# A change to a kernel

A Trainium2 kernel in Tile for eight cores. Each change is traced through the code before it is run; then its result is given, and at the end why.

## The inputs

From the reference program:

~~~python
kernel_name = 'mk_hybrid_d1_jaxref_r4_d764dd'
~~~

The reference program's inputs, by name, type and shape, before any split over the cores:

~~~text
L0_attn_a_x: bfloat16 [2, 2048, 256]
L0_attn_a_W_qkv: bfloat16 [256, 768]
L0_attn_a_b_qkv: bfloat16 [768]
L0_attn_a_ln_w: bfloat16 [256]
L0_attn_a_ln_b: bfloat16 [256]
L0_attn_b_W_q: bfloat16 [256, 256]
L0_attn_b_b_q: bfloat16 [256]
L0_attn_b_W_k: bfloat16 [256, 256]
L0_attn_b_b_k: bfloat16 [256]
L0_attn_b_W_v: bfloat16 [256, 256]
L0_attn_b_b_v: bfloat16 [256]
L0_attn_b_W_o: bfloat16 [256, 256]
L0_attn_b_b_o: bfloat16 [256]
L0_ffn_Wg: bfloat16 [256, 8]
L0_ffn_bg: bfloat16 [8]
L0_ffn_W1: bfloat16 [8, 256, 512]
L0_ffn_b1: bfloat16 [8, 512]
L0_ffn_W2: bfloat16 [8, 512, 256]
L0_ffn_b2: bfloat16 [8, 256]
~~~

## The kernel

This version passes the check below.

~~~python
import ml_dtypes
import numpy as np
import concourse.bass as bass
import concourse.tile as tile
from concourse import mybir
BF = mybir.dt.bfloat16
F32 = mybir.dt.float32
U32 = mybir.dt.uint32
ALU = mybir.AluOpType
ACTF = mybir.ActivationFunctionType
AX = mybir.AxisListType
T = 2048
D = 256
C = 256
E = 8
H = 512
def input_shard_spec():
    return {}
def _tables():
    a = np.arange(128)[:, None]
    b = np.arange(128)[None, :]
    band = ((b >= a - 64) & (b <= a - 1)).astype(np.float32) / 128.0
    tri = np.zeros((128, 128), np.float32)
    tri[:64, :64] = (b >= a)[:64, :64] / 128.0
    ident = np.eye(128, dtype=np.float32)
    blk = (a // 16 == b // 16).astype(np.float32)
    blk17 = np.repeat((a // 16 == np.arange(8)[None, :]).astype(np.float32), 17, axis=1)
    shared = np.concatenate([ident, band, tri, blk, blk17], axis=1).astype(ml_dtypes.bfloat16)
    first = band.copy()
    first[:64] = 0.0
    mask0 = np.stack([first] + [band] * 7)
    n = np.arange(8)[:, None] * C + np.arange(C)[None, :]
    dec = np.exp(-n.astype(np.float64) / T)
    decp = np.ascontiguousarray(dec.reshape(8, 2, 128).transpose(0, 2, 1)).astype(np.float32)
    decp = np.concatenate([decp, (1e-6 / decp.astype(np.float64)).astype(np.float32)], axis=2)
    iota = np.tile(np.arange(8, dtype=np.float32)[None, None, :], (8, 128, 1))
    mine = np.concatenate([decp, iota, mask0.astype(np.float32)], axis=2)
    return shared, np.ascontiguousarray(mine)
def kernel(tc, ins, outs):
    nc = tc.nc
    x = ins["L0_attn_a_x"]
    out = outs[0]
    shared_np, mine_np = _tables()
    shared_d = nc.inline_tensor(shared_np, name="c_shared")
    mine_d = nc.inline_tensor(mine_np, name="c_mine")
    from contextlib import ExitStack
    with ExitStack() as st:
        cp = st.enter_context(tc.sbuf_pool(name="const", bufs=1))
        wp = st.enter_context(tc.sbuf_pool(name="work", bufs=2))
        hp = st.enter_context(tc.sbuf_pool(name="hid", bufs=9))
        ps_h = st.enter_context(tc.psum_pool(name="psh", bufs=2))
        ps_o = st.enter_context(tc.psum_pool(name="pso", bufs=2))
        ps_m = st.enter_context(tc.psum_pool(name="psm", bufs=4))
        nc.scalar.preload_act_table_set("gelu_and_others")
        pid = nc.sync.partition_id()
        row0 = pid * C
        haloff = ((pid + 7) % 8) * C + 192
        xs = [cp.tile([128, 2, D], BF, name=f"xs{b}") for b in range(2)]
        halo = cp.tile([128, D], BF, name="halo")
        wqkv = cp.tile([128, 2, 768], BF, name="wqkv")
        shared = cp.tile([128, 648], BF, name="shared")
        mine = cp.tile([128, 140], F32, name="mine")
        dec, iota, mask0 = mine[:, 0:4], mine[:, 4:12], mine[:, 12:140]
        browa = cp.tile([6, 128], BF, name="browa")
        brow = cp.tile([34, 128], BF, name="brow")
        wg = cp.tile([128, 2, E], BF, name="wg")
        w1 = cp.tile([128, E, 2, H], BF, name="w1")
        w2 = cp.tile([128, E, 4, D], BF, name="w2")
        b2 = cp.tile([8, D], BF, name="b2")
        wraw = cp.tile([128, 4, 2, D], BF, name="wraw")
        bkr = cp.tile([1, D], BF, name="bkr")
        lnw = cp.tile([128, D], BF, name="lnw")
        lnb = cp.tile([128, D], BF, name="lnb")
        bva = cp.tile([1, D], BF, name="bva")
        bvb = cp.tile([128, D], BF, name="bvb")
        bob = cp.tile([128, D], BF, name="bob")
        bgb = cp.tile([128, E], BF, name="bgb")
        def bcast(name, n, lo=0):
            return ins[name][:].unsqueeze(0)[:, lo : lo + n].broadcast_to([128, n])
        nc.scalar.dma_start(out=shared[:], in_=shared_d[:, :])
        nc.scalar.dma_start(out=browa[0:6, :], in_=ins["L0_attn_a_b_qkv"].rearrange("(j p) -> j p", p=128))
        nc.scalar.dma_start(out=wqkv[:], in_=ins["L0_attn_a_W_qkv"].rearrange("(k p) n -> p k n", p=128))
        nc.scalar.dma_start(out=brow[0:32, :], in_=ins["L0_ffn_b1"].rearrange("e (j p) -> (e j) p", p=128))
        nc.scalar.dma_start(out=brow[32:34, :], in_=ins["L0_attn_b_b_q"].rearrange("(j p) -> j p", p=128))
        nc.gpsimd.dma_start(out=bva[:], in_=ins["L0_attn_a_b_qkv"][512:768].unsqueeze(0))
        nc.gpsimd.dma_start(out=lnb[:], in_=bcast("L0_attn_a_ln_b", D))
        nc.gpsimd.dma_start(out=lnw[:], in_=bcast("L0_attn_a_ln_w", D))
        for b in range(2):
            nc.sync.dma_start(
                out=xs[b][:], in_=x[b, bass.ds(row0, C), :].rearrange("(n p) d -> p n d", p=128)
            )
            nc.sync.dma_start(out=halo[64 * b : 64 * b + 64, :], in_=x[b, bass.ds(haloff, 64), :])
        nc.sync.dma_start(out=mine[:], in_=mine_d[bass.ds(pid, 1), :, :].rearrange("o p f -> p (o f)"))
        nc.sync.dma_start(out=wg[:], in_=ins["L0_ffn_Wg"].rearrange("(k p) e -> p k e", p=128))
        nc.sync.dma_start(out=bgb[:], in_=bcast("L0_ffn_bg", E))
        for e in range(0, E, 2):
            nc.sync.dma_start(
                out=w1[:, e : e + 2], in_=ins["L0_ffn_W1"][e : e + 2].rearrange("e (k p) h -> p e k h", p=128)
            )
            if e == 0:
                nc.sync.dma_start(out=b2[:], in_=ins["L0_ffn_b2"][:, :])
            nc.sync.dma_start(
                out=w2[:, e : e + 2], in_=ins["L0_ffn_W2"][e : e + 2].rearrange("e (k p) d -> p e k d", p=128)
            )
        nc.sync.dma_start(out=bvb[:], in_=bcast("L0_attn_b_b_v", D))
        nc.sync.dma_start(out=bob[:], in_=bcast("L0_attn_b_b_o", D))
        nc.sync.dma_start(out=bkr[:], in_=ins["L0_attn_b_b_k"][:].unsqueeze(0))
        for i, nm in enumerate("qkvo"):
            nc.sync.dma_start(
                out=wraw[:, i], in_=ins["L0_attn_b_W_" + nm].rearrange("(o p) c -> p o c", p=128)
            )
        ident = shared[:, 0:128]
        band = shared[:, 128:256]
        tri = shared[0:64, 256:320]
        blk = shared[:, 384:512]
        blk17 = shared[:, 512:648]
        ones = cp.tile([1, 128], BF, name="ones")
        nc.vector.memset(ones[:], 1.0)
        warm = cp.tile([128, 256], BF, name="warm")
        nc.vector.memset(warm[:], 0.0)
        sBs = [cp.tile([64, 128], BF, name=f"sB{i}") for i in range(2)]
        for sb in sBs:
            nc.gpsimd.memset(sb[:], 0.0)
        mhalf = cp.tile([128, 2], F32, name="mhalf")
        nc.vector.memset(mhalf[:], -0.5)
        bvd = cp.tile([128, 2, D], F32, name="bvd")
        def warm_up(n):
            pw = ps_h.tile([128, 256], F32, name="pwarm", tag="ph")
            for i in range(n):
                nc.tensor.matmul(pw[:], warm[:, 0:128], warm[:], start=True, stop=True)
        bqk = cp.tile([128, 6], F32, name="bqk")
        bcol = cp.tile([128, 34], F32, name="bcol")
        def bias_cols(dst, src, n):
            pt = ps_m.tile([128, n], BF, name="pt_b", tag="m")
            nc.tensor.transpose(pt[:], src[:], ident[0:n, 0:n])
            nc.vector.tensor_copy(dst[:], pt[:])
        wT = cp.tile([128, 4, 2, D], BF, name="wT")
        def weight_T():
            for i in range(4):
                pt = ps_m.tile([128, 2, D], BF, name="pt_w", tag="m")
                for k in range(2):
                    for o in range(2):
                        nc.tensor.transpose(
                            pt[:, k, 128 * o : 128 * o + 128], wraw[:, i, o, 128 * k : 128 * k + 128], ident
                        )
                nc.scalar.copy(wT[:, i], pt[:])
                yield
        def evac(eng, dst, src):
            if eng == "act":
                nc.scalar.copy(dst, src)
            else:
                nc.vector.tensor_copy(dst, src)
        def ln_stats(srcs, tag):
            n = len(srcs)
            mv = wp.tile([128, n, 2], F32, name="mv", tag="mv" + tag)
            rs = wp.tile([128, n], F32, name="rs", tag="rs" + tag)
            bs = wp.tile([128, n, 6], F32, name="bs", tag="bs" + tag)
            for i, s in enumerate(srcs):
                nc.vector.bn_stats(bs[:, i], s)
            for i in range(n):
                nc.vector.bn_aggr(mv[:, i], bs[:, i])
            nc.vector.tensor_scalar_add(rs[:], mv[:, :, 1], 1e-5)
            nc.gpsimd.tensor_tensor(rs[:], rs[:], mhalf[:, 0:n], ALU.pow)
            return mv, rs
        def normalize(dst, src, mv, rs, i):
            nc.vector.tensor_scalar(dst, src, mv[:, i, 0:1], rs[:, i : i + 1], ALU.subtract, ALU.mult)
        xnT = cp.tile([128, 2, 2, 320], BF, name="xnT")
        def halo_ln():
            mv, rs = ln_stats([halo[:]], "h")
            yield
            hn = wp.tile([128, D], BF, name="hn")
            normalize(hn[:], halo[:], mv, rs, 0)
            yield
            pt = ps_m.tile([128, 2, 128], BF, name="pt_h", tag="m")
            for k in range(2):
                nc.tensor.transpose(pt[:, k], hn[:, 128 * k : 128 * k + 128], ident)
            nc.scalar.copy(xnT[:, :, :, 0:64], pt[:].rearrange("p k (b t) -> p k b t", b=2))
            yield
        def transpose2(tile, dst, eng):
            if eng == "both":
                pts = [ps_m.tile([128, 2, 128], BF, name="pt_x", tag="m") for k in range(2)]
                for n in range(2):
                    for k in range(2):
                        nc.tensor.transpose(pts[k][:, n], tile(n, k), ident)
                nc.vector.tensor_copy(dst[:, 0], pts[0][:].rearrange("p n t -> p (n t)"))
                nc.scalar.copy(dst[:, 1], pts[1][:].rearrange("p n t -> p (n t)"))
            else:
                pt = ps_m.tile([128, 2, 2, 128], BF, name="pt_x", tag="m")
                for n in range(2):
                    for k in range(2):
                        nc.tensor.transpose(pt[:, k, n], tile(n, k), ident)
                evac(eng, dst, pt[:].rearrange("p k n t -> p k (n t)"))
        def ln_T(srcs, dst, tag, eng):
            mv, rs = ln_stats(srcs, tag)
            yield
            xns = []
            for n in range(2):
                xn = wp.tile([128, D], BF, name="xn", tag=f"xn{n}{tag}")
                normalize(xn[:], srcs[n], mv, rs, n)
                xns.append(xn)
            yield
            transpose2(lambda n, k: xns[n][:, 128 * k : 128 * k + 128], dst, eng)
            yield
        x1 = [cp.tile([128, 2, D], F32, name=f"x1_{b}") for b in range(2)]
        def attn_a(b, eng):
            yield from ln_T(
                [xs[b][:, n] for n in range(2)], xnT[:, :, b, 64:320], "a", "both" if b == 0 else "act"
            )
            qT = wp.tile([128, 2, C], BF, name="qT")
            kT = wp.tile([128, 2, 320], BF, name="kT")
            for j in range(2):
                pq = ps_m.tile([128, C], F32, name="pq", tag="m")
                for k in range(2):
                    nc.tensor.matmul(
                        pq[:], wqkv[:, k, 128 * j : 128 * j + 128], xnT[:, k, b, 64:320],
                        start=(k == 0), stop=(k == 1),
                    )
                nc.scalar.activation(qT[:, j], pq[:], ACTF.Identity, bias=bqk[:, j : j + 1])
                pk = ps_m.tile([128, 320], F32, name="pk", tag="m")
                for k in range(2):
                    nc.tensor.matmul(
                        pk[:], wqkv[:, k, 256 + 128 * j : 384 + 128 * j], xnT[:, k, b, :],
                        start=(k == 0), stop=(k == 1),
                    )
                if eng == "act":
                    nc.scalar.activation(kT[:, j], pk[:], ACTF.Identity, bias=bqk[:, 2 + j : 3 + j])
                else:
                    nc.vector.tensor_scalar_add(kT[:, j], pk[:], bqk[:, 2 + j : 3 + j])
            yield
            v = wp.tile([128, 3, D], BF, name="v")
            for n in range(3):
                m = 128 if n < 2 else 64
                pv = ps_m.tile([128, D], F32, name="pv", tag="m")
                for k in range(2):
                    nc.tensor.matmul(
                        pv[0:m], xnT[:, k, b, 128 * n : 128 * n + m], wqkv[:, k, 512:768],
                        start=(k == 0), stop=False,
                    )
                nc.tensor.matmul(pv[0:m], ones[:, 0:m], bva[:], start=False, stop=True)
                nc.scalar.copy(v[0:m, n], pv[0:m])
            yield
            xlb = wp.tile([128, 2, D], F32, name="xlb")
            for n in range(2):
                nc.gpsimd.tensor_tensor(xlb[:, n], xs[b][:, n], lnb[:], ALU.add)
            sAs = []
            for n in range(2):
                sc = ps_m.tile([128, 192], F32, name="sc", tag="m")
                for k in range(2):
                    nc.tensor.matmul(
                        sc[:, 0:128], kT[:, k, 128 * n : 128 * n + 128], qT[:, k, 128 * n : 128 * n + 128],
                        start=(k == 0), stop=(k == 1),
                    )
                for k in range(2):
                    nc.tensor.matmul(
                        sc[0:64, 128:192], kT[:, k, 128 * n + 128 : 128 * n + 192],
                        qT[:, k, 128 * n + 64 : 128 * n + 128], start=(k == 0), stop=(k == 1),
                    )
                sA = wp.tile([128, 128], BF, name="sA", tag=f"sA{n}")
                sAs.append(sA)
                nc.vector.tensor_tensor(sA[:], sc[:, 0:128], mask0 if n == 0 else band, ALU.mult)
                nc.vector.tensor_tensor(sBs[n][:, 64:128], sc[0:64, 128:192], tri, ALU.mult)
            yield
            pos = []
            for n in range(2):
                po = ps_m.tile([128, D], F32, name="po", tag="m")
                nc.tensor.matmul(po[:], sAs[n][:], v[:, n], start=True, stop=False)
                nc.tensor.matmul(po[:], sBs[n][:], v[0:64, n + 1], start=False, stop=True)
                pos.append(po)
            yield
            mv, rs = ln_stats([po[:] for po in pos], "o")
            ts = []
            for n in range(2):
                t = wp.tile([128, D], F32, name="t_o", tag=f"t_o{n}")
                nc.vector.scalar_tensor_tensor(t[:], pos[n][:], mv[:, n, 0:1], lnw[:], ALU.subtract, ALU.mult)
                ts.append(t)
            yield
            for n in range(2):
                nc.vector.scalar_tensor_tensor(
                    x1[b][:, n], ts[n][:], rs[:, n : n + 1], xlb[:, n], ALU.mult, ALU.add
                )
            yield
        class Ffn:
            def __init__(self, src, dst):
                self.src, self.dst, self.h, self.open = src, dst, {}, []
                self.xT = wp.tile([128, 2, C], BF, name="xT")
                self.G = wp.tile([128, 2, 8], F32, name="G")
                self.acc = wp.tile([128, 2, D], F32, name="acc")
            def pre(self, eng):
                xT, G = self.xT, self.G
                yield from ln_T(self.src, xT[:], "f", eng)
                pl = ps_m.tile([128, 2, 8], F32, name="pl", tag="m")
                for n in range(2):
                    for k in range(2):
                        nc.tensor.matmul(
                            pl[:, n], xT[:, k, 128 * n : 128 * n + 128], wg[:, k], start=(k == 0), stop=(k == 1)
                        )
                lg = wp.tile([128, 2, 8], F32, name="lg")
                nc.vector.tensor_tensor(lg[:], pl[:], bgb[:].unsqueeze(1).broadcast_to([128, 2, 8]), ALU.add)
                top = wp.tile([128, 2, 8], F32, name="top")
                idx = wp.tile([128, 2, 8], U32, name="idx")
                d = wp.tile([128, 2, 8], F32, name="d")
                for n in range(2):
                    nc.vector.max(top[:, n], lg[:, n])
                nc.vector.tensor_tensor(d[:], top[:], top[:, :, 0:1].broadcast_to([128, 2, 8]), ALU.subtract)
                th = wp.tile([128, 2, 8], F32, name="th")
                nc.scalar.activation(th[:], d[:], ACTF.Tanh, scale=0.1)
                for n in range(2):
                    nc.vector.max_index(idx[:, n], top[:, n], lg[:, n])
                idf = wp.tile([128, 2, 2], F32, name="idf")
                nc.vector.tensor_copy(idf[:], idx[:, :, 0:2])
                yield
                eq = wp.tile([128, 2, 2, 8], F32, name="eq")
                nc.vector.tensor_tensor(
                    eq[:], iota.unsqueeze(1).unsqueeze(1).broadcast_to([128, 2, 2, 8]),
                    idf[:].unsqueeze(3).broadcast_to([128, 2, 2, 8]), ALU.is_equal,
                )
                ex = wp.tile([128, 2, 8], F32, name="ex")
                nc.vector.tensor_scalar(ex[:], th[:], -1.0, 1.0, ALU.mult, ALU.add)
                nc.vector.reciprocal(ex[:], ex[:])
                nc.vector.tensor_scalar(ex[:], ex[:], 2.0, -1.0, ALU.mult, ALU.add)
                z = wp.tile([128, 2], F32, name="z")
                nc.vector.reduce_sum(z[:], ex[:], axis=AX.X)
                den = wp.tile([128, 2], F32, name="den")
                nc.vector.scalar_tensor_tensor(den[:], z[:], 1e-9, ex[:, :, 1], ALU.mult, ALU.add)
                nc.vector.tensor_scalar_add(den[:], den[:], 1.0)
                g = wp.tile([128, 2, 2], F32, name="g")
                nc.vector.reciprocal(g[:, :, 0], den[:])
                nc.vector.tensor_tensor(g[:, :, 1], g[:, :, 0], ex[:, :, 1], ALU.mult)
                yield
                Gb = wp.tile([128, 2, 8], BF, name="Gb")
                nc.vector.tensor_tensor(
                    eq[:], eq[:], g[:].unsqueeze(3).broadcast_to([128, 2, 2, 8]), ALU.mult
                )
                nc.vector.tensor_tensor(G[:], eq[:, :, 0], eq[:, :, 1], ALU.add)
                nc.gpsimd.tensor_copy(Gb[:], G[:])
                self.Gb = Gb
                yield
            def bias2(self, ns=(0, 1)):
                pg = ps_m.tile([8, 2, 128], BF, name="pg", tag="m")
                for n in range(2):
                    nc.tensor.transpose(pg[:, n], self.Gb[:, n], ident)
                gT = wp.tile([8, 2, 128], BF, name="gT")
                nc.vector.tensor_copy(gT[:], pg[:])
                yield
                pb = ps_m.tile([128, 2, D], F32, name="pb", tag="m")
                lo, hi = ns[0], ns[-1] + 1
                for n in ns:
                    nc.tensor.matmul(pb[:, n], gT[:, n], b2[:], start=True, stop=True)
                nc.vector.tensor_tensor(self.acc[:, lo:hi], self.acc[:, lo:hi], pb[:, lo:hi], ALU.add)
                yield
            def layer1(self, e, jps=(0, 1)):
                if 0 in jps:
                    self.h[e] = hp.tile([128, 4, C], BF, name="hT")
                hT = self.h[e]
                for jp in jps:
                    ph = ps_h.tile([128, 2, C], F32, name="ph", tag="ph")
                    for j in range(2):
                        hb = 2 * jp + j
                        for k in range(2):
                            nc.tensor.matmul(
                                ph[:, j], w1[:, e, k, 128 * hb : 128 * hb + 128], self.xT[:, k],
                                start=(k == 0), stop=(k == 1),
                            )
                    for j in range(2):
                        hb = 2 * jp + j
                        nc.scalar.activation(
                            hT[:, hb], ph[:, j], ACTF.Gelu, bias=bcol[:, 4 * e + hb : 4 * e + hb + 1]
                        )
            def layer2(self, e, ns=(0, 1), close=True):
                hT = self.h[e]
                if not self.open:
                    self.po = ps_o.tile([128, 2, D], F32, name="po2", tag="o")
                for n in ns:
                    for hb in range(4):
                        nc.tensor.matmul(
                            self.po[:, n], hT[:, hb, 128 * n : 128 * n + 128], w2[:, e, hb],
                            start=(hb == 0), stop=(hb == 3),
                        )
                    self.open.append(n)
                if not close:
                    return
                for n in self.open:
                    o = self.dst[n] if e == E - 1 else self.acc[:, n]
                    a = self.src[n] if e == 0 else self.acc[:, n]
                    nc.vector.scalar_tensor_tensor(
                        o, self.po[:, n], self.G[:, n, e : e + 1], a, ALU.mult, ALU.add
                    )
                self.open = []
        x2 = [cp.tile([128, 2, D], F32, name=f"x2_{b}") for b in range(2)]
        x3 = [cp.tile([128, 2, D], F32, name=f"x3_{b}") for b in range(2)]
        x2b = [cp.tile([128, 2, D], F32, name=f"x2b_{b}") for b in range(2)]
        yo = [cp.tile([128, n * D], BF, name=f"yo_{i}") for i, n in enumerate((2, 1, 1))]
        every = [cp.tile([128, 8, n * D], BF, name=f"every{i}") for i, n in enumerate((2, 1, 1))]
        comp = [cp.tile([128, 2, 17], F32, name=f"comp{b}") for b in range(2)]
        kvall = [cp.tile([128, 8, 34], F32, name=f"kvall{b}") for b in range(2)]
        def attn_b(b, gather):
            xT = wp.tile([128, 2, C], BF, name="xTb")
            yield from ln_T([x2[b][:, n] for n in range(2)], xT[:], "b", "both")
            for n in range(2):
                nc.gpsimd.tensor_tensor(x2b[b][:, n], x2[b][:, n], bob[:], ALU.add)
            vv = wp.tile([128, 2, 2, 129], BF, name="vv")
            for g in range(2):
                nc.gpsimd.tensor_copy(vv[:, :, g, 128:129], dec[:, 0:2].unsqueeze(2))
            kf = wp.tile([128, 2, D], BF, name="kf")
            for n in range(2):
                pkv = ps_m.tile([128, 2, D], F32, name="pkv", tag="m")
                for k in range(2):
                    nc.tensor.matmul(
                        pkv[:, 0], xT[:, k, 128 * n : 128 * n + 128], wT[:, 1, k, :], start=(k == 0), stop=False
                    )
                nc.tensor.matmul(pkv[:, 0], ones[:], bkr[:], start=False, stop=True)
                for k in range(2):
                    nc.tensor.matmul(
                        pkv[:, 1], xT[:, k, 128 * n : 128 * n + 128], wT[:, 2, k, :], start=(k == 0), stop=(k == 1)
                    )
                nc.scalar.activation(kf[:, n], pkv[:, 0], ACTF.Relu)
                nc.vector.scalar_tensor_tensor(
                    vv[:, n, :, 0:128], pkv[:, 1].rearrange("p (g f) -> p g f", g=2), dec[:, n : n + 1],
                    bvd[:, n].rearrange("p (g f) -> p g f", g=2), ALU.mult, ALU.add,
                )
            yield
            pkk = ps_m.tile([128, 2, 129], F32, name="pkk", tag="m")
            for g in range(2):
                for n in range(2):
                    nc.tensor.matmul(
                        pkk[:, g], kf[:, n, 128 * g : 128 * g + 128], vv[:, n, g], start=(n == 0), stop=(n == 1)
                    )
            tm = wp.tile([128, 2, 128], F32, name="tm")
            nc.vector.tensor_tensor(
                tm[:], pkk[:, :, 0:128], blk.unsqueeze(1).broadcast_to([128, 2, 128]), ALU.mult
            )
            nc.vector.tensor_copy(comp[b][:, :, 16:17], pkk[:, :, 128:129])
            nc.vector.reduce_sum(
                comp[b][:, :, 0:16], tm[:].rearrange("p g (h e) -> p g e h", e=16), axis=AX.X
            )
            gather(b, kvall[b][:], comp[b][:].rearrange("p g e -> p (g e)"))
            yield
            qf = wp.tile([128, 2, C], BF, name="qf")
            for j in range(2):
                pq = ps_m.tile([128, C], F32, name="pqb", tag="m")
                for k in range(2):
                    nc.tensor.matmul(
                        pq[:], wT[:, 0, k, 128 * j : 128 * j + 128], xT[:, k], start=(k == 0), stop=(k == 1)
                    )
                nc.scalar.activation(qf[:, j], pq[:], ACTF.Relu, bias=bcol[:, 32 + j : 33 + j])
            yield
            kv = wp.tile([128, 2, 17], F32, name="kv")
            nc.vector.reduce_sum(
                kv[:].rearrange("p g e -> p (g e)"), kvall[b][:].rearrange("p r f -> p f r"), axis=AX.X
            )
            kvb = wp.tile([128, 2, 136], BF, name="kvb")
            nc.vector.tensor_tensor(
                kvb[:].rearrange("p g (h e) -> p g h e", e=17),
                blk17.rearrange("p (h e) -> p h e", e=17).unsqueeze(1).broadcast_to([128, 2, 8, 17]),
                kv[:].unsqueeze(2).broadcast_to([128, 2, 8, 17]), ALU.mult,
            )
            yield
            obs = []
            for n in range(2):
                pn = ps_m.tile([128, 2, 8, 17], F32, name="pn", tag="m")
                for g in range(2):
                    nc.tensor.matmul(
                        pn[:, g], qf[:, g, 128 * n : 128 * n + 128],
                        kvb[:, g].rearrange("p (h e) -> p h e", e=17), start=True, stop=True,
                    )
                rd = wp.tile([128, 2, 8], F32, name="rd", tag=f"rd{n}")
                nc.vector.tensor_scalar_add(rd[:], pn[:, :, :, 16], dec[:, 2 + n : 3 + n])
                obs.append((pn, rd))
            for n, (pn, rd) in enumerate(obs):
                nc.vector.reciprocal(rd[:], rd[:])
            for n, (pn, rd) in enumerate(obs):
                ob = wp.tile([128, 2, 8, 16], BF, name="ob", tag=f"ob{n}")
                nc.vector.tensor_tensor(
                    ob[:], pn[:, :, :, 0:16], rd[:].unsqueeze(3).broadcast_to([128, 2, 8, 16]), ALU.mult
                )
                obs[n] = ob
            yield
            oT = wp.tile([128, 2, C], BF, name="oT")
            transpose2(lambda n, g: obs[n][:, g].rearrange("p h e -> p (h e)"), oT, "both")
            yield
            for n in range(2):
                po = ps_m.tile([128, D], F32, name="pw", tag="m")
                for g in range(2):
                    nc.tensor.matmul(
                        po[:], oT[:, g, 128 * n : 128 * n + 128], wT[:, 3, g, :], start=(g == 0), stop=(g == 1)
                    )
                nc.vector.tensor_tensor(x3[b][:, n], x2b[b][:, n], po[:], ALU.add)
            yield
        def pair(t):
            return [t[:, n] for n in range(2)]
        def single(fn):
            fn()
            yield
        def bvd_gen():
            for n in range(2):
                nc.gpsimd.tensor_scalar(bvd[:, n], bvb[:], dec[:, n : n + 1], None, ALU.mult)
            yield
        ET = mybir.EngineType
        with tc.collective(
            replica_groups=[list(range(8))],
            shared_outs=[kvall[0][:], kvall[1][:], every[0][:], every[1][:], every[2][:]],
            sems=5,
        ) as cc, tc.manual_schedule(engines={ET.PE, ET.Activation, ET.DVE, ET.Pool}):
            sems = cc.sems
            def gather(i, dst, src):
                inc = cc.remote_dma_broadcast_einops(dst, src, remote_sem=sems[i], repeat="R p f -> S p R f")
                cc.wait_inc(sems[i], inc, acquire=[dst])
            def ship(i):
                gather(2 + i, every[i][:], yo[i][:])
                if i == 0:
                    nc.sync.dma_start(
                        out=out[0].rearrange("(r n p) d -> p r n d", r=8, p=128),
                        in_=every[0][:].rearrange("p r (n d) -> p r n d", n=2),
                    )
                else:
                    nc.sync.dma_start(
                        out=out[1].rearrange("(r n p) d -> p r n d", r=8, p=128)[:, :, i - 1], in_=every[i][:]
                    )
            yo0 = yo[0][:].rearrange("p (n d) -> p n d", n=2)
            f = [
                Ffn(pair(x1[0]), pair(x2[0])),
                Ffn(pair(x1[1]), pair(x2[1])),
            ]
            a0, a1, hl = attn_a(0, "dve"), attn_a(1, "act"), halo_ln()
            p = [f[0].pre("both"), f[1].pre("act")]
            w, bd = weight_T(), bvd_gen()
            bb = [attn_b(0, gather), attn_b(1, gather)]
            def go(*gs):
                for g in gs:
                    next(g, None)
            warm_up(36)
            go(a0, hl, a0, hl)
            bias_cols(bqk, browa, 6)
            go(a0, hl, a1)
            go(a0, a0, a0, a1, a1, a0, a0)
            warm_up(4)
            bias_cols(bcol, brow, 34)
            go(a1)
            warm_up(4)
            go(a0, p[0])
            go(a1)
            warm_up(10)
            go(p[0], p[0])
            side = {}
            def at(i, q, *gs):
                side.setdefault((i, q), []).extend(gs)
            def bias(fi):
                yield from f[fi].bias2((0,) if fi == 3 else (0, 1))
            def pre(fi):
                f.append(Ffn(pair(x3[fi - 2]), pair(yo0) if fi == 2 else [yo[1][:], yo[2][:]]))
                yield from f[fi].pre("both")
            for fi in range(4):
                g = bias(fi)
                at(8 * fi + 3, 0, g)
                at(8 * fi + 4, 0, g)
            at(0, 0, p[0])
            at(0, 1, p[0], a1)
            at(1, 0, p[0])
            at(1, 1, a1)
            at(1, 3, a1)
            at(2, 1, a1, bd)
            at(2, 3, p[1])
            at(3, 2, p[1])
            at(3, 3, p[1])
            at(4, 1, w)
            at(4, 2, p[1])
            at(4, 3, p[1])
            at(5, 1, w)
            at(5, 2, p[1])
            at(6, 0, w)
            at(6, 3, w)
            for j in range(2):
                i0 = 8 * (j + 1)
                d = (0, 2)[j]
                b = bb[j]
                def rel(r, *gs):
                    at(i0 + 1 + (r - d) // 4, (r - d) % 4, *gs)
                at(i0, 3, b)
                if j == 0:
                    rel(2, b)
                else:
                    at(i0, 1, b)
                for r in (3, 6, 8, 9, 13, 15, 18, 20):
                    rel(r, b)
                p.append(pre(2 + j))
                rel(20, p[2 + j])
                rel(25, p[2 + j])
                rel(27, p[2 + j])
                i0 += 8
                at(i0, 0, p[2 + j])
                at(i0 + 1, 0, p[2 + j])
                at(i0 + 1, 1, p[2 + j])
            for i in range(32):
                fi, e = divmod(i, 8)
                if e == 0 and fi >= 2:
                    f[fi - 1].layer2(E - 1)
                    go(*side.get((i, 3), []))
                    if fi == 3:
                        ship(0)
                    for q in range(2):
                        f[fi].layer1(0, (q,))
                        go(*side.get((i, q), []))
                    continue
                for q in range(4):
                    if q < 2:
                        f[fi].layer1(e, (q,))
                    elif i:
                        fp, ep = divmod(i - 1, 8)
                        if fp < 3 or q == 2:
                            f[fp].layer2(ep, (q - 2,), close=(fp == 3 or q == 3))
                    go(*side.get((i, q), []))
            f[3].layer2(E - 1, (0,))
            ship(1)
            last = f[3].bias2((1,))
            for e in range(E):
                f[3].layer2(e, (1,))
                if e in (1, 2):
                    go(last)
            ship(2)
~~~

## The check

Each version is built for the chip and then run in the instruction-level simulator with its race detector on. The run must end, and the outputs must be finite and agree with the reference within bounds. A version can fail by a data race, a semaphore race, a deadlock, NaN or inf, wrong values, a read of memory that it has not written, or a refusal by the build. The simulator fills memory that was never written with NaN and refuses most reads of bytes that still belong to an earlier tile. Tile gives a tile its slot at its first write; tiles of one tag take their slots in the order in which the code first writes them, while other ready work may be reordered; a deadlock over slots is found when the kernel is built.

## Change 1, to the kernel above

~~~diff
--- before.py
+++ after.py
@@ -152,11 +152,13 @@
                 nc.vector.tensor_copy(dst, src)
         def ln_stats(srcs, tag):
             n = len(srcs)
-            mv = wp.tile([128, n, 2], F32, name="mv", tag="mv" + tag)
-            rs = wp.tile([128, n], F32, name="rs", tag="rs" + tag)
             bs = wp.tile([128, n, 6], F32, name="bs", tag="bs" + tag)
             for i, s in enumerate(srcs):
                 nc.vector.bn_stats(bs[:, i], s)
+            return ln_close(bs, n, tag)
+        def ln_close(bs, n, tag):
+            mv = wp.tile([128, n, 2], F32, name="mv", tag="mv" + tag)
+            rs = wp.tile([128, n], F32, name="rs", tag="rs" + tag)
             for i in range(n):
                 nc.vector.bn_aggr(mv[:, i], bs[:, i])
             nc.vector.tensor_scalar_add(rs[:], mv[:, :, 1], 1e-5)
@@ -190,8 +192,13 @@
                     for k in range(2):
                         nc.tensor.transpose(pt[:, k, n], tile(n, k), ident)
                 evac(eng, dst, pt[:].rearrange("p k n t -> p k (n t)"))
-        def ln_T(srcs, dst, tag, eng):
-            mv, rs = ln_stats(srcs, tag)
+        def ln_T(srcs, dst, tag, eng, split=False):
+            bs = wp.tile([128, 2, 6], F32, name="bs", tag="bs" + tag)
+            nc.vector.bn_stats(bs[:, 0], srcs[0])
+            if split:
+                yield
+            nc.vector.bn_stats(bs[:, 1], srcs[1])
+            mv, rs = ln_close(bs, 2, tag)
             yield
             xns = []
             for n in range(2):
@@ -302,13 +309,13 @@
                 for n in range(2):
                     nc.vector.max(top[:, n], lg[:, n])
                 nc.vector.tensor_tensor(d[:], top[:], top[:, :, 0:1].broadcast_to([128, 2, 8]), ALU.subtract)
-                th = wp.tile([128, 2, 8], F32, name="th")
-                nc.scalar.activation(th[:], d[:], ACTF.Tanh, scale=0.1)
                 for n in range(2):
                     nc.vector.max_index(idx[:, n], top[:, n], lg[:, n])
                 idf = wp.tile([128, 2, 2], F32, name="idf")
                 nc.vector.tensor_copy(idf[:], idx[:, :, 0:2])
                 yield
+                th = wp.tile([128, 2, 8], F32, name="th")
+                nc.scalar.activation(th[:], d[:], ACTF.Tanh, scale=0.1)
                 eq = wp.tile([128, 2, 2, 8], F32, name="eq")
                 nc.vector.tensor_tensor(
                     eq[:], iota.unsqueeze(1).unsqueeze(1).broadcast_to([128, 2, 2, 8]),
@@ -395,7 +402,7 @@
         kvall = [cp.tile([128, 8, 34], F32, name=f"kvall{b}") for b in range(2)]
         def attn_b(b, gather):
             xT = wp.tile([128, 2, C], BF, name="xTb")
-            yield from ln_T([x2[b][:, n] for n in range(2)], xT[:], "b", "both")
+            yield from ln_T([x2[b][:, n] for n in range(2)], xT[:], "b", "both", split=True)
             for n in range(2):
                 nc.gpsimd.tensor_tensor(x2b[b][:, n], x2[b][:, n], bob[:], ALU.add)
             vv = wp.tile([128, 2, 2, 129], BF, name="vv")
@@ -532,14 +539,12 @@
             go(a0, hl, a0, hl)
             bias_cols(bqk, browa, 6)
             go(a0, hl, a1)
-            go(a0, a0, a0, a1, a1, a0, a0)
-            warm_up(4)
+            go(a0, a0, a0, a1, a0, a1, a0)
             bias_cols(bcol, brow, 34)
             go(a1)
             warm_up(4)
             go(a0, p[0])
-            go(a1)
-            warm_up(10)
+            warm_up(4)
             go(p[0], p[0])
             side = {}
             def at(i, q, *gs):
@@ -558,16 +563,17 @@
             at(1, 0, p[0])
             at(1, 1, a1)
             at(1, 3, a1)
-            at(2, 1, a1, bd)
-            at(2, 3, p[1])
-            at(3, 2, p[1])
+            at(2, 1, a1)
+            at(2, 3, a1, bd)
+            at(3, 1, p[1])
             at(3, 3, p[1])
-            at(4, 1, w)
-            at(4, 2, p[1])
-            at(4, 3, p[1])
-            at(5, 1, w)
-            at(5, 2, p[1])
+            at(4, 1, p[1])
+            at(4, 3, w)
+            at(5, 1, p[1])
+            at(5, 2, w)
+            at(5, 3, p[1])
             at(6, 0, w)
+            at(6, 1, p[1])
             at(6, 3, w)
             for j in range(2):
                 i0 = 8 * (j + 1)
@@ -575,12 +581,13 @@
                 b = bb[j]
                 def rel(r, *gs):
                     at(i0 + 1 + (r - d) // 4, (r - d) % 4, *gs)
+                at(i0, 2, b)
                 at(i0, 3, b)
                 if j == 0:
                     rel(2, b)
                 else:
                     at(i0, 1, b)
-                for r in (3, 6, 8, 9, 13, 15, 18, 20):
+                for r in (4, 6, 9, 10, 14, 15, 18, 20):
                     rel(r, b)
                 p.append(pre(2 + j))
                 rel(20, p[2 + j])
@@ -588,13 +595,14 @@
                 rel(27, p[2 + j])
                 i0 += 8
                 at(i0, 0, p[2 + j])
-                at(i0 + 1, 0, p[2 + j])
                 at(i0 + 1, 1, p[2 + j])
+                at(i0 + 1, 2, p[2 + j])
             for i in range(32):
                 fi, e = divmod(i, 8)
                 if e == 0 and fi >= 2:
-                    f[fi - 1].layer2(E - 1)
-                    go(*side.get((i, 3), []))
+                    for n in range(2):
+                        f[fi - 1].layer2(E - 1, (n,))
+                        go(*side.get((i, 2 + n), []))
                     if fi == 3:
                         ship(0)
                     for q in range(2):
@@ -607,7 +615,7 @@
                     elif i:
                         fp, ep = divmod(i - 1, 8)
                         if fp < 3 or q == 2:
-                            f[fp].layer2(ep, (q - 2,), close=(fp == 3 or q == 3))
+                            f[fp].layer2(ep, (q - 2,), close=(fp == 3 or q == 3 or ep == E - 1))
                     go(*side.get((i, q), []))
             f[3].layer2(E - 1, (0,))
             ship(1)
~~~

### Trace

1. Hunks in order.
 - `ln_stats` is split: `bn_stats` stays, and `ln_close(bs, n, tag)` makes `mv`, `rs` and the power.
 - `ln_T` makes `bs` itself (pool `wp`, tag `"bs"+tag`) and may yield between the two `bn_stats`.
 - `pre`: tile `th` and its Tanh move past a yield.
 - `attn_b` uses `split=True`.
 - Prologue: a0/a1 order changes, one `warm_up(4)` goes, a `go(a1)` goes, and `warm_up(10)` becomes 4.
 - Side table for a1, bd, p[1] and w changes.
 - b gains `at(i0, 2, b)`; the rel list becomes (4, 6, 9, 10, 14, 15, 18, 20).
 - The last two p[2+j] places move from (i0+1,0),(i0+1,1) to (i0+1,1),(i0+1,2).
 - `layer2(E - 1)` at i = 16, 24 is done per n; `close` gains `ep == E - 1`.

2. `ln_close`. For tag "h", n = 1: `bs` [128,1,6], `mv` [128,1,2], `rs` [128,1], `mhalf[:, 0:1]`. For `ln_T`, n = 2 and `bs` is [128,2,6], both rows written before `ln_close(bs, 2, tag)`. The name `ln_close` is bound before any generator runs. Shapes, tags and engines are as before. Closed.

3. Tanh move. `d` is written by VectorE in pre segment 4. `th` is now written at the head of segment 5 and read by `nc.vector.tensor_scalar(ex[:], th[:], ...)` in that same segment, after it. Tag `d` has two slots, and only one `pre` at a time is between segments 4 and 5. Closed.

4. Segments of attn_a: 1 stats, 2 normalize, 3 transpose, 4 q/k, 5 v, 6 scores, 7 po, 8 stats/t, 9 x1. The prologue runs a0 1, 2, 3, a1 1, then a0 4, 5, 6, a1 2, a0 7, a1 3, a0 8, a1 4, a0 9. Then a1 5 at (0,1), 6 at (1,1), 7 at (1,3), 8 at (2,1), 9 at (2,3). That is nine each.
 Does a1 overwrite `sBs` before a0 reads it? a0 segment 7 reads it in the prologue, while a1 segment 6 writes it at (1,1). Ordered.
 Are the four slots of tag "m" enough while `pos` is held? a0 holds two po; a1 segment 3 with eng "act" adds one `pt_x`: three. For a1, `pos` is held from (1,3) to (2,1), with no side work at (2,0). No cycle of slots.

5. p[0]: segments 1, 2, 3 in the prologue, 4 at (0,0), 5 at (0,1), 6 at (1,0). `G` is first read at (1,3), since for fp = 0, ep = 0 only q == 3 closes. p[1]: a1 finishes x1[1] at (2,3), then p[1] runs at (3,1), (3,3), (4,1), (5,1), (5,3), (6,1): six segments, done before `layer1(0)` of f[1] at i = 8. w has four calls (4,3), (5,2), (6,0), (6,3) for four yields. bd at (2,3) precedes the reads of `bvd` from i = 10 on. Closed.

6. attn_b now has 4 (ln_T split) + kv, pkk, qf, kv reduce, ob, oT, x3 = 11 segments. Calls: (i0,2), (i0,3), one more, and eight rel: 11.
 j = 0: (8,2), (8,3), (9,2), (10,0), (10,2), (11,1), (11,2), (12,2), (12,3), (13,2), (14,0).
 j = 1: at i = 16 the loop runs sides 2 and 3 first, then 0 and 1, so (16,2), (16,3), (16,1), then rel(4) = (17,2), and so on up to (21,2).

7. Is x2[b][:, 0] written before the first split `bn_stats`? At i = 8, q = 2: fp = 0, ep = 7, so `ep == E - 1` closes and writes dst[0] before side (8,2). At q = 3, `self.open` is empty again, so a new po2 is made, and dst[1] is written before side (8,3). At i = 16 the `for n in range(2)` loop calls `layer2(7,(n,))`, close default True, then side 2 + n. Both are ordered. Tag "o" has two slots and each tile is read by its own close. Closed.

8. p[2]: rel(20) = (14,0), after b's last segment in the same list, which writes x3[0]. Then rel(25) = (15,1), rel(27) = (15,3), (16,0), (17,1), (17,2). Segment 6 holds the only write of G, `nc.vector.tensor_tensor(G[:], eq[:, :, 0], eq[:, :, 1], ALU.add)`, and lands in side (17,2).
 Who reads `G` at i = 17? At q = 2: fp, ep = 2, 0 and `close=(fp == 3 or q == 3 or ep == E - 1)` is False, so `return` comes before the read. Side (17,2) then writes G. At q = 3 the close reads it. Correct by one quarter.

9. p[3], j = 1, d = 2: rel(20) = (21,2), rel(25) = 17 + 23//4 = (22,3), rel(27) = 17 + 25//4 = (23,1), then (24,0), (25,1), (25,2). Six calls for six segments, so segment 6 runs in side (25,2).
 Is the reader again at q = 3? For i = 25, `divmod(24, 8)` = (3, 0), so fp = 3. At q = 2 the guard `fp < 3 or q == 2` holds and the call is `f[3].layer2(0, (0,), close=True)`, because `fp == 3` makes close True. It reaches `nc.vector.scalar_tensor_tensor(o, self.po[:, n], self.G[:, n, e : e + 1], a, ...)` with n = 0, e = 0, reading `G[:, 0, 0:1]`. Only after that does `go(*side.get((25, 2), []))` run segment 6.
 In the earlier table segment 6 was at (25,1), before this read.

10. Can scheduling repair the order? Dependencies follow the traced order: a read traced ahead of the write yields at most a write-after-read edge. `manual_schedule` covers DVE, and both instructions are on VectorE, so the read is issued first. f[3].G is a fresh tile from `wp`, tag "G", two slots, the earlier ones being f[0], f[1] and f[2]. No line writes f[3].G before (25,2). The read therefore finds a tile without a written byte; any slot of that tag last held an earlier Ffn's gates.

11. Remaining places. `bias` for f[3] at (27,0) and (28,0) uses Gb and acc after segment 6. `ship(0)` at i = 24 follows both closes of f[2] that write yo0. `ship(1)` and `ship(2)` are unchanged, as are the five semaphores. The collective order stays kvall 0, kvall 1, then every.

12. Weighing. The prologue, split statistics and b schedule are consistent. One fault is certain on every schedule: f[3]'s first gated sum reads `G` before the gates are computed, because f[3] closes at q = 2 where f[2] closes at q = 3. Expected form: a refused read of a tile never written, or of bytes still belonging to an earlier tile. NaN or a builder error about the unwritten tile is the less likely label.

Verdict before the run: it reads memory that it has not written, or goes out of bounds (chance of passing: 3 in 100).

### Result

The version read memory that it had not written, or went out of bounds.

~~~text
concourse.bass_interp.WorkerFailure: Worker process crashed during simulation: 1 (exit code 1), 2 (exit code 1), 3 (exit code 1), 4 (exit code 1), 5 (exit code 1), 6 (exit code 1), 7 (exit code 1), 8 (exit code 1)
Worker 1 raised RuntimeError: Attempt to read data for sbuf tensor G_1452 (id: 210) accessed memory that's potentially conflicting with
- G_208 (line 293, id: 58)
(The other workers' errors are in this exception's `raised`, and on stderr.)
~~~

## Trying a fix

Step 9 found this fault. `G_1452` (id 210) is likely f[3]'s gate tile, and `G_208` (line 293, id 58) an earlier `Ffn`'s. Segment 6 of p[3] must be issued before quarter 2 of i = 25; `2 - j` moves only that call and keeps p[2]'s new place.

~~~diff
--- before.py
+++ after.py
@@ -597,5 +597,5 @@
                 at(i0, 0, p[2 + j])
                 at(i0 + 1, 1, p[2 + j])
-                at(i0 + 1, 2, p[2 + j])
+                at(i0 + 1, 2 - j, p[2 + j])
             for i in range(32):
                 fi, e = divmod(i, 8)
~~~

For j = 1 the list of (25, 1) now holds p[3] twice, so segments 5 and 6 run in turn and `G` is written before the close at q = 2. For j = 0 nothing moves. Both tables still give six calls, and neither segment holds a PSUM tile. The remaining risk is a hidden fault in the split statistics or the b schedule; a recount of the segments and slots shows none. Chance of passing: 93 in 100.

The patched version passed the check.

The run confirms that issuing segment 6 of p[3] in side (25,1) clears the refusal, in the simulator only; the patched version was not run on a chip. The patch cures the order. It gives up the change's later place for that segment: segments 5 and 6 of p[3] now run back to back. Moving segment 5 to (25,0), its place before the change, would separate them again. No hunk was tested alone.

## Why change 1 failed

The rule is that the write of a tile must be traced before its first read, since dependencies follow traced order. Before the change, side (25,1) held the last segment of p[3], one quarter ahead of the read.

A chip would be harmed (not run): both instructions are VectorE's and its queue is strict FIFO, so expert 0 of f[3] would be scaled by leftover gates for n = 0.

The trace in hindsight. Step 9 decided it, with step 8 showing why f[2] survives the same table and step 10 excluding a reordering; these three hold. The result settles the doubt between labels in step 12: the refusal is the one for bytes possibly belonging to an earlier tile. The trace named no second fault, and the run of the patched version showed none. That version keeps the hunks closed in steps 2 to 7, and its run supports those closures together, in the simulator only.

To carry over. When a hand-placed slot table moves the producer segments for all loop values at once, find the first consumer separately for each value. Here `close` makes f[3] read `G` at q = 2 but f[2] only at q = 3.
